# A change to a kernel

A Trainium2 kernel in raw Bass. Each change is traced through the code before it is run; then its result is given, and at the end why.

## The inputs

From the reference program:

~~~python
kernel_name = 'mk_gps_d1_gnn_r8_4f7cbd'
~~~

The reference program's inputs, by name, type and shape:

~~~text
x: float32 [6250, 256]
src: int32 [100000]
dst: int32 [100000]
edge_type_16: int32 [100000]
edge_weight1: float32 [100000, 1]
L0_gnn_weight: float32 [16, 256, 256]
L0_mix_Wqkv: float32 [256, 768]
L0_mix_Wproj: float32 [256, 256]
L0_mix_bproj: float32 [256]
L0_mix_ln_g: float32 [256]
L0_mix_ln_b: float32 [256]
L0_mix_Wg1: float32 [256, 64]
L0_mix_bg1: float32 [64]
L0_mix_Wg2: float32 [64, 256]
L0_mix_bg2: float32 [256]
L0_ffn_router_w: float32 [8, 256]
L0_ffn_w1: float32 [8, 256, 256]
L0_ffn_b1: float32 [8, 256]
L0_ffn_w2: float32 [8, 256, 256]
L0_ffn_b2: float32 [8, 256]
~~~

## The kernel

This version passes the check below. Parts that the changes do not touch are left out, as marked.

~~~python
import itertools
import math
from contextlib import ExitStack
import concourse.bass as bass
from concourse import mybir
ALU = mybir.AluOpType
ACT = mybir.ActivationFunctionType
AX = mybir.AxisListType
F32 = mybir.dt.float32
F32R = mybir.dt.float32r
I32 = mybir.dt.int32
U32 = mybir.dt.uint32
P = 128
# ... lines 14 to 25 left out
def gps_layer(nc, x, src, dst, rel, norm, Wr, Wqkv, Wproj, bproj, ln_g, ln_b, Wg1, bg1, Wg2, bg2,
              router_w, w1, b1, w2, b2, out):
    N, C = x.shape
    E = src.shape[0]
    R = Wr.shape[0]
    X = router_w.shape[0]
    G = Wg1.shape[1]
    NT = -(-N // P)
    TAIL = N - (NT - 1) * P
    NP = NT // 2
    CC = C // P
# ... lines 37 to 41 left out
    EARLY = 3
    CUT = 3
# ... lines 44 to 50 left out
    EB = 8
    ET = ER * EB
    EROW = EB * P
    K2 = 24
# ... lines 55 to 60 left out
    VW = P + 1
    KVW = C + CC * VW
    KEPT = K2
    REST = NT - KEPT
    GROUPS = -(-REST // 7)
    WC = 4
# ... lines 67 to 84 left out
    with ctx:
# ... lines 86 to 91 left out
        raw = sb("raw", [P, 2, CC * WC * C], F32)
# ... lines 93 to 99 left out
        ones = sb("ones", [P, P], F32)
# ... lines 101 to 111 left out
        flag = sb("flag", [1, 1], I32)
# ... lines 113 to 119 left out
        with ExitStack() as one:
# ... lines 121 to 131 left out
            with ExitStack() as early:
# ... lines 133 to 135 left out
                sk = sb("sk", [P, 2, KVW], F32, early)
# ... lines 137 to 153 left out
        bank = [ctx.enter_context(nc.psum_tensor(f"bank{b}", [P, 512], F32)) for b in range(8)]
        setup_at = itertools.count(GAP)
        def setup_raw(rows, *shape):
            n = math.prod(shape)
            at = next(setup_at)
            while at % 8 or at < setup_raw.end:
                at = next(setup_at)
# ... lines 161 to 184 left out
        kept = rs[:, 3584:3584 + CC * VW]
        kept3 = kept.rearrange("p (c w) -> p c w", c=CC)
        kmb1 = lnbb[:].rearrange("p c n -> p (c n)")
# ... lines 188 to 196 left out
        rel_raw = [xres[:, NT - 8 * (4 - n):NT - 8 * (3 - n), :].rearrange("p a c -> p (a c)") for n in range(4)]
# ... lines 198 to 219 left out
        cnt = small[:, 26:27]
# ... lines 221 to 240 left out
        rel_in = [sem(f"rel_in{n}") for n in range(4)]
        flag_ready = sem("flag_ready")
        raw_in = [sem(f"raw_in{b}") for b in range(2)]
# ... lines 244 to 249 left out
        w_lo = sem("w_lo")
# ... lines 251 to 268 left out
        hgt_hi = sem("hgt_hi")
        hgt_cp = sem("hgt_cp")
# ... lines 271 to 317 left out
        add_a = sem("add_a")
# ... lines 319 to 321 left out
        k1_pe, k1_dve, k1_shift, k1_exp, ctx1_mm, ctx1_add = (
            sem("kept_" + n) for n in ("pe", "dve", "shift", "exp", "mm", "add"))
        sk_in = [sem(f"sk_in{b}") for b in range(2)]
# ... lines 325 to 338 left out
        def apart(eng):
            eng.sem_inc(waited[eng_names.index(eng.engine)], 1)
        def first_phase_over(eng):
# ... lines 342 to 346 left out
            eng.wait_ge(add_a, 3 * NT)
# ... lines 348 to 351 left out
        ALL_ADDS = 3 * NT
# ... lines 353 to 360 left out
        def late_tile(k):
            return not isinstance(k, int) or k >= K2
        def copied(k, j):
            return (tbl_dve if j % 2 else tbl_act), 4 * k + j // 2 + 1
        def at(k, n):
            return isinstance(k, int) and k == n
        def early_pair(k, i):
            return (k - K2) // 2 if isinstance(k, int) else i - K2 // 2
# ... lines 369 to 375 left out
        def _(sp):
# ... lines 377 to 400 left out
            def stores(k, i, b):
                sp.wait_ge(xt_lo, k + 1)
                sp.dma_start(xt_d[bass.ds(k, 1)].rearrange("a p f -> (a p) f"),
# ... lines 404 to 416 stand in the diff
            def load_kept(k, i):
                if isinstance(k, int):
                    for b in range(2):
                        sp.wait_ge(kv_st[b], 16 * KEPT // 2)
                    sp.wait_ge(k1_pe, 2)
                else:
                    sp.wait_ge(ctx1_mm, early_pair(k, i))
                for h in range(2):
                    sp.dma_start(sk[:, h, :], kv_d[bass.ds(2 * early_pair(k, i) + h, 1)].rearrange("a p f -> (a p) f")
                                 ).then_inc(sk_in[h], 16)
            table_rows = table.rearrange("(k p r) c -> p k (r c)", p=P, r=R)
# ... lines 428 to 434 left out
            sp.wait_ge(sum_a, ER)
# ... lines 436 to 447 stand in the diff
                sp.dma_start(halves(xtp[:, 0:nt, :]), xt_d[bass.ds(2 * p, nt)].rearrange("a p f -> p a f")).then_inc(xtp_in, 16)
                sp.dma_start(halves(hgp[:, 0:nt, :]), hg_d[bass.ds(2 * p, nt)].rearrange("a p f -> p a f")).then_inc(xtp_in, 16)
            def store_pair(p, nt):
# ... lines 451 to 453 left out
                                 xres[:, bass.ds(2 * p, 2), :]).then_inc(out_st, 16)
# ... lines 455 to 460 stand in the diff
                store_pair(p - 2, 2)
# ... lines 462 to 467 left out
        def _(pool):
# ... lines 469 to 479 left out
            pool.memset(ones[:], 1.0).then_inc(consts, 1)
# ... lines 481 to 498 left out
            def roots(k):
                pool.wait_ge(var_ready, k + 1)
                apart(pool)
                pc.link(pool, pool.tensor_scalar(ve[:, 0:1], mva[:, k, 1:2], EPS, None, ALU.add))
# ... lines 503 to 508 left out
                pc.link(pool, pool.tensor_scalar(ve[:, 1:2], ve[:, 1:2], EPS, None, ALU.add))
                pool.tensor_tensor(s2a[:, k:k + 1], ve[:, 1:2], half[:, 0:1], ALU.pow).then_inc(s2_ready, 1)
            def add_bias(k):
                pool.wait_ge(xn_ready, k + 1)
                xk = xres[:, bass.ds(k, 1), :].rearrange("p a c -> p (a c)")
                pool.tensor_tensor(xk, xk, bpb[:], ALU.add).then_inc(bias_in, 1)
            def roots_ahead():
# ... lines 516 to 518 left out
                pc.link(pool, pool.tensor_scalar(vea[:], mva[:, K2:NT, 1], EPS, None, ALU.add))
# ... lines 520 to 522 left out
                pc.link(pool, pool.tensor_scalar(vea[:], vea[:], EPS, None, ALU.add))
# ... lines 524 to 530 left out
            def early_gathers(k, i, b, nxt):
                n = ROWS * EARLY
                for r in early_rows(k):
# ... lines 534 to 538 left out
                    for j in range(EARLY):
                        if nxt and r == ROWS - 1 and j == 1:
                            early_indices(*nxt)
                        at = b * n + r * EARLY + j
                        pool.indirect_dma_start(
                            ring_a[:, r * EARLY + j, :], None, table[0:LIMIT, :],
                            bass.IndirectOffsetOnAxis(ap=idxa[:, at:at + 1], axis=0)).then_inc(gath_a[r], 16)
# ... lines 546 to 566 left out
                early_gathers(2 * i, i, 0, (2 * i + 1, i, 1))
                early_gathers(2 * i + 1, i, 1, (2 * i + 2, i + 1, 0))
# ... lines 569 to 579 stand in the diff
                pool.wait_ge(far_init, 2)
                pool.affine_select(out=f_low, in_=f_low, compare_op=ALU.is_gt, fill=0.0, base=0,
# ... lines 582 to 589 left out
                with pool.Fori(0, ET) as t:
# ... lines 591 to 593 left out
                    pool.indirect_dma_start(stg[:, 0, :], None, table,
                                            bass.IndirectOffsetOnAxis(ap=f_i[:, 0:1], axis=0),
                                            bounds_check=NT * P * R - 1, oob_is_err=False).then_inc(far_in, 16)
# ... lines 597 to 611 left out
            def next_indices(i, half, rows):
                n = EB - EARLY
                at = half * 2 * n
                pool.tensor_copy(idxcur[:, at:at + rows * n].rearrange("p (r e) -> p r e", e=n),
                                 g3[:, bass.ds(4 * i + 2 * half, rows), EARLY:EB]).then_inc(idx_cur, 1)
            def gathers(i, groups):
                n = EB - EARLY
                for s in range(groups):
# ... lines 620 to 624 left out
                    for j in range(PART[s % 2]):
# ... lines 626 to 632 left out
                        at = s // 2 * n + (s % 2) * CUT + j
                        pool.indirect_dma_start(
                            stg[:, (s % 4) * SUP + j, :], None, table,
                            bass.IndirectOffsetOnAxis(ap=idxcur[:, at:at + 1], axis=0)
                            ).then_inc(gath[s % 4], 16)
            def roots2(p, nt):
                pool.wait_ge(var2_ready, 2 * p + nt)
                apart(pool)
                pc.link(pool, pool.tensor_scalar(ve[:, 0:nt], mv[:, 0:nt, 1], EPS, None, ALU.add))
# ... lines 642 to 650 left out
            gathers(NP, TAIL_GROUPS)
            roots2(NP - 1, 2)
# ... lines 653 to 665 stand in the diff
                else:
                    act.wait_ge(raw_in[n % 2], 32 * (n // 2 - 1))
                act.copy(wreg[:, HI, n % 4].rearrange("p c r o -> p (c r o)"),
                         rel_raw[n] if n < 4 else raw[:, n % 2, :]).then_inc(w_hi, 1)
            for n in range(4):
                load_chunk(n)
# ... lines 672 to 696 left out
            def tile_act(k, i, b, nxt, rows=(), begin=False):
# ... lines 698 to 719 left out
                if not isinstance(i, int) or i > 0:
                    act.wait_ge(hg_st[b], 16 * i)
                if not isinstance(i, int) or i > 0:
                    act.wait_ge(hgt_cp, k - 1)
                act.copy(hgt[b][:], bank[2][:, 0:P]).then_inc(hgt_hi, 1)
                if begin or rows and nxt:
                    early_high(*nxt, 0)
                table_out(k, 4)
                table_out(k, 6)
                if late_tile(k) and b == 1:
                    exps_kept(k, i)
            def exps_kept(k, i):
                for h in range(2):
                    act.wait_ge(k1_shift, 2 * early_pair(k, i) + h + 1)
                    act.activation(sk[:, h, 0:C], sk[:, h, 0:C], ACT.Exp).then_inc(k1_exp, 1)
            act.wait_ge(wkv_in, 16)
            act.copy(wkvg[:, HI, :, 0:2 * C], wkv_raw[:]).then_inc(setup_act, 1)
            split_hi(0)
            act.wait_ge(dve_chain, WG1_READY)
# ... lines 739 to 742 left out
            for n in range(1, 4):
                split_hi(n)
# ... lines 745 to 774 left out
                    act.activation(slot[:, n, 0:C], slot[:, n, 0:C], ACT.Exp).then_inc(k_exp, 1)
            def beside(i, s):
# ... lines 777 to 798 stand in the diff
                S = 8 * i + s
# ... lines 800 to 803 left out
                at = EB * (4 * i + s // 2) + EARLY + (s % 2) * CUT
                for j in range(n):
                    act.activation(mh[:, (s % 2) * CUT + j, :], stg[:, (s % 4) * SUP + j, :], ACT.Copy,
                                   scale=nrm[:, bass.ds(at + j, 1)]).then_inc(msg_hi, 1)
# ... lines 808 to 867 left out
        def _(dve):
# ... lines 869 to 879 left out
            for b in range(2):
                for c in range(CC):
                    dve.memset(kvs[b][:, C + c * VW + P:C + c * VW + VW], 1.0)
            dve.memset(kmax[:], -3.0e38)
            dve.wait_ge(cleared, 2)
            def edge_words():
                dve.wait_ge(edges_in, 16 * 16)
                ch.inc(dve.scalar_tensor_tensor(out=words[0][:, 0:EROW], in0=src_r, scalar=float(R), in1=rel_r,
                                                op0=ALU.mult, op1=ALU.add))
                ch.inc(dve.tensor_copy(words[0][:, EROW:2 * EROW], dst_r))
                ch.link(dve, dve.tensor_scalar(known, src_r, float(KNOWN * P), None, ALU.is_lt))
                dve.tensor_tensor_scan(rank, known, known, 0.0, ALU.add, ALU.max).then_inc(edges_used, 1)
            def key_value_low():
                dve.wait_ge(setup_act, 1)
                ch.inc(dve.tensor_tensor(wkvg[:, LO, :, 0:2 * C], wkv_raw[:], halves(wkvg[:, HI, :, 0:2 * C]),
                                         ALU.subtract))
# ... lines 896 to 914 left out
            def late_weights_low():
# ... lines 916 to 921 left out
                dve.tensor_tensor(wproj[:, LO], wp_raw[:], halves(wproj[:, HI]), ALU.subtract).then_inc(proj_lo, 1)
            def split_lo(n):
                dve.wait_ge(w_hi, n + 1)
                dve.tensor_tensor(wreg[:, LO, n % 4].rearrange("p c r o -> p (c r o)"),
                                  rel_raw[n] if n < 4 else raw[:, n % 2, :],
                                  halves(wreg[:, HI, n % 4].rearrange("p c r o -> p (c r o)")),
                                  ALU.subtract).then_inc(w_lo, 1)
# ... lines 929 to 938 left out
            def normalise(k, i, b):
# ... lines 940 to 946 left out
                dve.tensor_scalar(xn[b][:], xres[:, bass.ds(k, 1), :].rearrange("p a c -> p (a c)"),
                                  mva[:, bass.ds(k, 1), :].rearrange("p a c -> p (a c)")[:, 0:1],
                                  rstda[:, bass.ds(k, 1)], ALU.subtract, ALU.mult).then_inc(xn_ready, 1)
# ... lines 950 to 958 left out
            def xt_low(k, b):
                dve.wait_ge(xt_hi, k + 1)
                dve.tensor_tensor(xt[b][:, LO].rearrange("p c n -> p (c n)"), bank[1][:, 0:C],
                                  halves(xt[b][:, HI].rearrange("p c n -> p (c n)")), ALU.subtract).then_inc(xt_lo, 1)
            pt = Tally(part)
            def partition_keep(n):
                s, nb = 1 << n, EROW >> n + 1
                before = rank.rearrange("p (b h r) -> p b h r", h=2, r=s)[:, :, 0, s - 1:s].to_broadcast([ER, nb, s])
                pt.link(dve, dve.tensor_tensor(
                    keep_t.rearrange("p (b r) -> p b r", r=s), before,
                    falling[0:ER, EROW // 2 - s:EROW // 2].unsqueeze(1).to_broadcast([ER, nb, s]), ALU.add))
# ... lines 970 to 980 left out
            def columns_out(w):
                dve.wait_ge(cols_pe, w + 1)
                for h in range(2):
# ... lines 984 to 987 left out
                    elif w == 1:
                        ins = dve.tensor_tensor(d3[:, :, js], got, loq[:].unsqueeze(2).to_broadcast([P, ER, 4]),
                                                ALU.subtract)
# ... lines 991 to 993 left out
            def outside(n):
# ... lines 995 to 1000 left out
                elif n == 2:
                    pt.link(dve, dve.scalar_tensor_tensor(out=mask, in0=dpr[:], scalar=WIN - 1.0, in1=mask,
                                                          op0=ALU.is_gt, op1=ALU.add))
# ... lines 1004 to 1007 left out
                elif n == 4:
                    pt.link(dve, dve.tensor_reduce(cnt, mask, AX.X, ALU.add))
                    pt.link(dve, dve.tensor_tensor(dsl3, d3, loq3, ALU.add))
                elif n == 5:
                    pt.link(dve, dve.scalar_tensor_tensor(out=dsl, in0=dsl, scalar=-float(FAR), in1=mask,
                                                          op0=ALU.add, op1=ALU.mult))
                    pt.link(dve, dve.tensor_scalar(dsl, dsl, float(FAR), None, ALU.add))
                    assert pt.n == FAR_MASKED
                elif n == 6:
                    pt.link(dve, dve.scalar_tensor_tensor(out=dpr[:], in0=mask, scalar=-10.0 * PAD_DST, in1=dpr[:],
                                                          op0=ALU.mult, op1=ALU.add))
# ... lines 1019 to 1043 left out
            def early_prepare(k, i, b, r):
# ... lines 1045 to 1052 left out
                for j in range(EARLY):
                    dve.wait_ge(hi_a, EARLY * q + j + 1)
                    dve.scalar_tensor_tensor(out=ml_a[:, m + j, :], in0=ring_a[:, r * EARLY + j, :],
                                             scalar=nrm[:, bass.ds(EB * q + j, 1)], in1=halves(mh_a[:, m + j, :]),
                                             op0=ALU.mult, op1=ALU.subtract).then_inc(lo_a, 1)
            def early_add(k, i, b, r):
# ... lines 1059 to 1062 left out
                if not isinstance(k, int) or q > 0:
                    dve.wait_ge(add_a, early_adds(k, i, b, r) - (1 if r % 2 else 2))
                for lo, hi, d in window_parts(r % 2):
                    if isinstance(k, int) and not 0 <= t + d < NT:
                        continue
                    xk = xres[lo:hi, bass.ds(t + d, 1), :].rearrange("p a c -> p (a c)")
                    dve.tensor_tensor(xk, bank[7 * (r % 2)][lo:hi, 0:C], xk, ALU.add).then_inc(add_a, 1)
            def tile_dve(k, i, b, tall, nxt, rows=(), begin=False):
                plain = not late_tile(k)
# ... lines 1072 to 1080 stand in the diff
                    dve.wait_ge(hg_act, k)
                dve.scalar_tensor_tensor(out=hgn[:, 0, :], in0=bank[2][:, 0:G], scalar=s2a[:, bass.ds(k, 1)], in1=g1b[:],
                                         op0=ALU.mult, op1=ALU.add).then_inc(hg_pre, 1)
# ... lines 1084 to 1087 left out
                if 0 in rows:
                    early_add(k, i, b, 0)
                if at(k, K2):
                    dve.wait_ge(k1_pe, 2)
                    dve.tensor_copy(kmb1, bank[7][:, 0:C]).then_inc(k1_dve, 1)
                if 2 in rows:
                    early_prepare(k, i, b, 2)
                table_out(k, 1)
                if 1 in rows:
                    early_add(k, i, b, 1)
                if 3 in rows:
                    early_prepare(k, i, b, 3)
                table_out(k, 3)
                if plain:
                    ahead(k, 1)
                if nxt:
                    xt_low(nxt[0], nxt[2])
                dve.wait_ge(kv_cp, 2 * k + 2)
                if not isinstance(k, int) or k > 0:
                    dve.wait_ge(kmax_up, k)
                dve.tensor_tensor(kmax[0:tall], kmax[0:tall], kvs[b][0:tall, 0:C], ALU.max).then_inc(kmax_up, 1)
                dve.wait_ge(hgt_hi, k + 1)
                dve.tensor_tensor(hgt[b][G:2 * G, :], bank[2][G:2 * G, 0:P], halves(hgt[b][G:2 * G, :]),
                                  ALU.subtract).then_inc(hgt_cp, 1)
                if 2 in rows:
                    early_add(k, i, b, 2)
# ... lines 1114 to 1119 stand in the diff
                    early_add(k, i, b, 3)
                if late_tile(k) and b == 1:
                    for h in range(2):
                        dve.wait_ge(sk_in[h], 16 * early_pair(k, i) + 16)
                        if isinstance(k, int) and h == 0:
                            dve.wait_ge(k1_dve, 4)
                        dve.tensor_tensor(sk[:, h, 0:C], sk[:, h, 0:C], kmb1, ALU.subtract).then_inc(k1_shift, 1)
                table_out(k, 7)
                if plain:
                    ahead(k, 3)
# ... lines 1130 to 1135 stand in the diff
                    for c in range(CC):
                        dve.tensor_scalar(dg1[:, c * P:(c + 1) * P], ident[:], kcol1[:, c:c + 1], None,
                                          ALU.mult).then_inc(k1_dve, 1)
# ... lines 1139 to 1147 left out
            dve.wait_ge(w_lo, 4)
# ... lines 1149 to 1154 left out
            tile_dve(K2 + 1, K2 // 2, 1, P, (K2 + 2, K2 // 2 + 1, 0), rows)
            with dve.Fori(K2 // 2 + 1, NP) as i:
# ... lines 1157 to 1165 stand in the diff
                ins.then_inc(k_shift_diag, 1)
            dve.wait_ge(kmb_mm, 1)
            ch.link(dve, dve.tensor_copy(dg[:], bank[1][:, 0:C]))
            dve.tensor_tensor(fade, kcol1, kcol, ALU.subtract).then_inc(k1_dve, 1)
            def shifts(g):
                for n in range(len(group(g))):
                    dve.wait_ge(kv_in[n], 16 * g + 16)
                    dve.tensor_tensor(slot[:, n, 0:C], slot[:, n, 0:C], dg[:], ALU.subtract).then_inc(k_shift, 1)
                if g == 0:
                    fade_kept()
            def fade_kept():
                dve.wait_ge(k1_exp, KEPT + 1)
                dve.wait_ge(ctx1_add, KEPT // 2 + 1)
                for c in range(CC):
                    ch.inc(dve.tensor_scalar(kmax[:, c * P:(c + 1) * P], kept3[:, c, 0:P], fade[:, c:c + 1], None,
# ... lines 1181 to 1188 stand in the diff
                fch = Tally(dve_chain)
                with dve.Fori(0, ET) as t:
# ... lines 1191 to 1194 left out
                    dve.tensor_scalar(f_turn, ones[:], dcol, None, ALU.mult).then_inc(far_turn, 1)
# ... lines 1196 to 1198 left out
                    fch.link(dve, dve.tensor_reduce(f_dup, f_turn, AX.X, ALU.add))
                    dve.scalar_tensor_tensor(out=f_i[:, 2:3], in0=f_dup, scalar=float(FAR), in1=dcol,
                                             op0=ALU.mult, op1=ALU.add).then_inc(far_uniq, 1)
# ... lines 1202 to 1206 left out
                    dve.tensor_tensor(stg[:, 2, :], bank[7][:, 0:C], stg[:, 1, :], ALU.add).then_inc(far_sum, 1)
                with dve.Fori(0, NT) as k:
                    dve.wait_ge(far_ld, 16 * k + 16 * (NT + 3))
                    xk = xres[:, bass.ds(k, 1), :]
                    dve.tensor_tensor(xk, xk, stg[:, 3:4, :], ALU.add).then_inc(far_x, 1)
# ... lines 1212 to 1214 left out
            def SELECT(i, s, groups):
# ... lines 1216 to 1221 left out
                at = EB * (4 * i + s // 2) + EARLY + (s % 2) * CUT
                dve.tensor_tensor(sel[:, (s % 2) * CUT:(s % 2) * CUT + n, :],
                                  edge_window(s // 2 % 2).unsqueeze(1).to_broadcast([P, n, P]),
                                  dpr[:, bass.ds(at, n)].unsqueeze(2).to_broadcast([P, n, P]),
                                  ALU.is_equal).then_inc(sel_done, 1)
            def MSGS(i, s, groups):
                if s >= groups:
                    return
                at = EB * (4 * i + s // 2) + EARLY + (s % 2) * CUT
                done = (EB - EARLY) * (4 * i + s // 2) + (s % 2) * CUT
                for j in range(PART[s % 2]):
                    m = (s % 2) * CUT + j
                    dve.wait_ge(msg_hi, done + j + 1)
                    dve.scalar_tensor_tensor(out=ml[:, m, :], in0=stg[:, (s % 4) * SUP + j, :],
                                             scalar=nrm[:, bass.ds(at + j, 1)], in1=halves(mh[:, m, :]),
                                             op0=ALU.mult, op1=ALU.subtract).then_inc(msg_lo, 1)
            def adds(i, u):
# ... lines 1239 to 1241 left out
                for a, b, t in window_parts(u % 2):
# ... lines 1243 to 1245 left out
                    dve.tensor_tensor(xk, bank[u % 2][a:b, 0:C], xk, ALU.add).then_inc(edge_add, 1)
# ... lines 1247 to 1256 left out
            def GATE(p, nt):
# ... lines 1258 to 1260 left out
                dve.scalar_tensor_tensor(out=cols2(ogf, n), in0=cols2(gate, n), scalar=1.0,
                                         in1=cols2(bank[4][:], n), op0=ALU.add, op1=ALU.mult).then_inc(og_dve, 1)
            def GATE_LOW(p, nt):
                dve.wait_ge(og_hi, p + 1)
                dve.tensor_tensor(og[:, LO, :, 0:nt * P], cols2(ogf, nt * P),
                                  halves(og[:, HI, :, 0:nt * P]), ALU.subtract).then_inc(og_lo, 1)
            def STATS(p, nt):
                xp = xres[:, bass.ds(2 * p, nt), :]
                dve.wait_ge(proj_mm, p + 1)
                dve.wait_ge(edge_add, ALL_ADDS if isinstance(p, int) and p == NP else adds_before(p + 1, 1))
                ch.link(dve, dve.tensor_tensor(xp, bank[4][:].rearrange("p (a c) -> p a c", a=2)[:, 0:nt], xp, ALU.add))
# ... lines 1272 to 1278 left out
            def MEAN(p, nt):
# ... lines 1280 to 1282 left out
                dve.tensor_scalar(rst1[:, 0:nt], rstd[:, 0:nt], 1.0, None, ALU.add).then_inc(shift_dve, 1)
            def TURN_LOW(p, nt):
                dve.wait_ge(tt_hi, p + 1)
                dve.tensor_tensor(tt[:, LO, :, 0:nt * P], cols2(bank[5][:], nt * P),
                                  halves(tt[:, HI, :, 0:nt * P]), ALU.subtract).then_inc(tt_lo, 1)
            def TOP(p, nt):
                dve.wait_ge(logit_mm, p + 1)
                got = bank[5][:, 0:nt * 2 * X].rearrange("p (a h e) -> p a e h", a=nt, h=2)
                ch.link(dve, dve.tensor_reduce(lg[:, 0:nt], got, AX.X, ALU.add))
# ... lines 1292 to 1296 left out
                dve.tensor_tensor(dlt[:, 0:nt], top[:, 0:nt, 0], top[:, 0:nt, 1], ALU.subtract).then_inc(gap_dve, 1)
                for a in range(nt):
                    ch.inc(dve.max_index(smallu[:, a, :], top[:, a, :], lg[:, a, :]))
            def COMB(p, nt):
# ... lines 1301 to 1316 left out
                dve.tensor_tensor(comb[:, 0:nt], cb2[:, 0:nt], lg[:, 0:nt], ALU.add).then_inc(comb_dve, 1)
            def COMB_LOW(p, nt):
                dve.wait_ge(c3_hi, p + 1)
                dve.tensor_tensor(c3[:, 0:nt, 1, 0:X], comb[:, 0:nt], halves(c3[:, 0:nt, 0, 0:X]),
                                  ALU.subtract).then_inc(c3_lo, 1)
            def BIAS2_ADD(p, nt):
# ... lines 1323 to 1325 left out
                dve.tensor_tensor(xp, bank[4][:].rearrange("p (a c) -> p a c", a=2)[:, 0:nt], xp,
                                  ALU.add).then_inc(b2_add, 1)
            def LOW(p, nt, e):
                n = nt * P
                dve.wait_ge(h_hi, X * p + e + 1)
                dve.tensor_tensor(ht[e % 2][:, LO, :, 0:n], cols2(hf[e % 2], n),
                                  halves(ht[e % 2][:, HI, :, 0:n]), ALU.subtract).then_inc(h_lo, 1)
            def ADD(p, nt, e):
# ... lines 1334 to 1341 left out
                for a in range(nt):
                    xk = xres[:, bass.ds(2 * p + a, 1), :].rearrange("p a c -> p (a c)")
                    dve.scalar_tensor_tensor(out=xk, in0=bank[6 + e % 2][:, a * C:(a + 1) * C],
                                             scalar=comb[:, a, e:e + 1], in1=xk, op0=ALU.mult,
                                             op1=ALU.add).then_inc(y_add, 1)
            def finish_context():
                ch.link(dve, dve.memset(ctxbd[:], 0.0))
                dve.wait_ge(ctx_mm, REST)
                for c in range(CC):
                    ch.inc(dve.tensor_tensor(rden[:, c:c + 1], bank[2 + c][:, P:P + 1], kden[:, c:c + 1], ALU.add))
                    ch.inc(dve.tensor_tensor(kmax[:, c * P:(c + 1) * P], bank[2 + c][:, 0:P], kmax[:, c * P:(c + 1) * P],
                                             ALU.add))
# ... lines 1354 to 1360 left out
            def query_low():
                dve.wait_ge(wqc_high, 1)
                dve.scalar_tensor_tensor(out=wqc[:, LO].rearrange("p c n -> p (c n)"), in0=bank[4][:], scalar=0.5,
                                         in1=halves(wqc[:, HI].rearrange("p c n -> p (c n)")), op0=ALU.mult,
                                         op1=ALU.subtract).then_inc(wqc_done, 1)
            def slot_of(i, s, groups, p1, n1, p2, n2):
                if not isinstance(i, int) and s == 0:
                    ch.n = ch.base + CHAIN2 * (i - 2)
                if isinstance(i, int):
                    if i == 0 and s < GROUPS:
                        shifts(s)
                    if i == 0 and s in SPLITS:
                        split_lo(4 + SPLITS.index(s))
# ... lines 1374 to 1387 left out
        def _(pe):
# ... lines 1389 to 1394 left out
            def gate_bias():
# ... lines 1396 to 1398 left out
                pe.matmul(bank[5][:, 0:G], ones[0:1, :], bg1r, start=False, stop=True).then_inc(setup_pe, 1)
# ... lines 1400 to 1406 left out
            def three(dst, stat, mov, k0=0, chunks=CC):
                n = 0
                for c in range(chunks):
                    for a, b in PASSES:
                        mm = pe.matmul(dst, stat(a, c), mov(b, c), start=(n == 0), stop=(n == 3 * chunks - 1))
# ... lines 1412 to 1420 left out
            def relations(k, b, j):
# ... lines 1422 to 1424 left out
                if isinstance(k, int) and k == 0:
                    pe.wait_ge(w_lo, j // 2 + 1)
# ... lines 1427 to 1437 left out
            def early_sums(k, i, b, r):
                q = early_row(k, i, b, r)
                if r >= 2 or not isinstance(k, int) or k > K2:
                    pe.wait_ge(add_a, early_adds(k, i, b, r) - 3)
                pe.wait_ge(selected_a, q + 1)
                for j in range(EARLY):
                    m = (r % 2) * EARLY + j
                    pe.wait_ge(lo_a, EARLY * q + j + 1)
                    pe.matmul(bank[7 * (r % 2)][:, 0:C], sel_a[:, m, :], mh_a[:, m, :], start=(j == 0), stop=False)
                    mm = pe.matmul(bank[7 * (r % 2)][:, 0:C], sel_a[:, m, :], ml_a[:, m, :], start=False,
                                   stop=(j == EARLY - 1))
                mm.then_inc(sum_a, 1)
            def contexts_kept(k, i):
                n = early_pair(k, i)
                pe.wait_ge(k1_exp, 2 * n)
                pe.wait_ge(ctx1_add, n)
                for c in range(CC):
                    for h in range(2):
                        mm = pe.matmul(bank[2][:, P + c * VW:P + (c + 1) * VW], sk[:, h, c * P:(c + 1) * P],
                                       sk[:, h, C + c * VW:C + (c + 1) * VW], start=(h == 0), stop=(h == 1))
                mm.then_inc(ctx1_mm, 1)
            def tile_pe(k, i, b, nxt, rows=()):
                pe.wait_ge(xt_lo, k + 1)
# ... lines 1461 to 1468 stand in the diff
                three(bank[2][:, 0:G], lambda a, c: xt[b][:, a, c, :],
# ... lines 1470 to 1472 left out
                for j in range(8):
                    if j % 2 == 0 and j // 2 in rows:
                        if at(k, K2) and j == 0:
                            pe.wait_ge(k1_dve, 1)
# ... lines 1477 to 1484 stand in the diff
                    relations(k, b, j)
# ... lines 1486 to 1501 left out
            with pe.Fori(K2 // 2 + 1, NP) as i:
# ... lines 1503 to 1511 stand in the diff
            pe.wait_ge(k_shift_diag, 2)
            pe.matmul(bank[1][:, 0:C], ones[:], dg[:], start=True, stop=True).then_inc(kmb_mm, 1)
            def contexts(g):
                for n, k in enumerate(group(g)):
                    pe.wait_ge(k_exp, SLOTS * g + n + 1)
                    rows = TAIL if k == NT - 1 else P
                    for c in range(CC):
                        mm = pe.matmul(bank[2 + c][:, 0:VW], slot[0:rows, n, c * P:(c + 1) * P],
                                       slot[0:rows, n, C + c * VW:C + (c + 1) * VW],
# ... lines 1521 to 1529 left out
            def SUMS(i, s, groups):
# ... lines 1531 to 1537 left out
                done = (EB - EARLY) * (4 * i + u) + (s % 2) * CUT
                for j in range(PART[s % 2]):
                    m = (s % 2) * CUT + j
                    pe.wait_ge(msg_lo, done + j + 1)
# ... lines 1542 to 1577 left out
            def LOGIT(p, nt):
                pe.wait_ge(tt_lo, p + 1)
                for a in range(nt):
                    at = a * 2 * X
                    for c in range(CC):
                        pe.matmul(bank[5][:, at:at + 2 * X], tt[:, HI, c, a * P:(a + 1) * P],
                                  rwh[:, c].rearrange("p h e -> p (h e)"), start=(c == 0), stop=False)
                    for c in range(CC):
                        mm = pe.matmul(bank[5][:, at:at + X], tt[:, LO, c, a * P:(a + 1) * P], rwh[:, c, HI, :],
# ... lines 1587 to 1604 left out
            def LAYER1(p, nt, e):
# ... lines 1606 to 1610 left out
                for v in range(CC):
                    mm = three(bank[2 + e % 2][:, v * 256:v * 256 + n],
                               lambda a, c: wreg[:, a, e // WC, c, e % WC, v * P:(v + 1) * P],
                               lambda h, c: tt[:, h, c, 0:n])
                mm.then_inc(h_mm, 1)
            def LAYER2(p, nt, e):
                pe.wait_ge(h_lo, X * p + e + 1 + BEGUN)
                pe.wait_ge(y_add, 2 * X * p + (nt * (e - 1) if e else -2) + AHEAD)
                for a in range(nt):
                    mm = three(bank[6 + e % 2][:, a * C:(a + 1) * C], lambda h, c: ht[e % 2][:, h, c, a * P:(a + 1) * P],
                               lambda h, c: wreg[:, h, 2 + e // WC, c, e % WC, :])
                mm.then_inc(y_mm, 1)
            def slot_of(i, s, groups, p1, n1, p2, n2):
                if isinstance(i, int):
                    if i == 0 and s < GROUPS:
                        contexts(s)
                    if (i, s) == (1, 6):
                        pe.wait_ge(w_lo, 8)
                in_slot(i, s, groups, p1, n1, p2, n2, SUMS=SUMS, OUT=OUT, GATES=GATES, PROJ=PROJ, TURN=TURN,
# ... lines 1630 to 1637 stand in the diff
                    pe.transpose(bank[6][:, 0:P], f_turn, ident[:]).then_inc(far_row, 1)
                    pe.wait_ge(far_msg, t + 1)
                    pe.matmul(bank[7][:, 0:C], f_same, stg[:, 3, :], start=True, stop=True).then_inc(far_mm, 1)
            pe.wait_ge(add_a, ALL_ADDS)
            run(pe, slot_of, NP, TAIL_GROUPS)
WG1_READY = 9
# ... lines 1644 to 1650 stand in the diff
    ("-COMB_LOW", "*SELECT", "-ADD 0", "-LOW 2", "*MSGS", "+GATE_ACT", "+GATE", "-LAYER1 3", "-LAYER2 1", "+GATE_HI", "*SUMS"),
    ("-ADD 1", "*SELECT", "-LOW 3", "*MSGS", "+GATE_LOW", "*WINDOW", "-LAYER1 4", "-LAYER2 2", "*SUMS", "+PROJ",
# ... lines 1653 to 1709 left out
~~~

## The check

Each version is built for the chip and then run in the instruction-level simulator with its race detector on. The run must end, and the outputs must be finite and agree with the reference within bounds. A version can fail by a data race, a semaphore race, a deadlock, NaN or inf, wrong values, a read of memory that it has not written, or a refusal by the build. The simulator fills memory that was never written with NaN and refuses most reads of bytes that still belong to an earlier tile. The race detector takes semaphore waits and drains, with what follows from them, as order. Queue order serves between TensorE's matmuls and transposes, except in the row-tile case below; on another engine it does not order a compute instruction's write after an earlier compute instruction's read, whatever the distance. It also counts as data races, when nothing orders them, two engines on one PSUM bank and 32-partition quadrant, reads included; two matmuls from different row tiles of one tiling mode into one bank and quadrant; and two Pool instructions in which different Q7 cores both read or both write the same 16 partitions, the cores being counted from each operand's start partition. A wait on an engine's compute instruction covers its earlier compute instructions. Most reads of SBUF or PSUM bytes last written under another tensor's name are refused, padding included.

## Change 1, to the kernel above

~~~diff
--- before.py
+++ after.py
@@ -404,13 +404,13 @@
                              halves(xt[b][:].rearrange("p h c n -> p (h c n)"))).then_inc(xt_st[b], 16)
                 sp.wait_ge(kv_cp, 2 * k + 2)
                 sp.dma_start(kv_d[bass.ds(k, 1)].rearrange("a p f -> (a p) f"), kvs[b][:]).then_inc(kv_st[b], 16)
-                if late_tile(k) and b == 0 and not at(k, NT - 1):
-                    load_kept(k, i)
                 for h in range(PIECES):
                     sp.wait_ge(*copied(k, 2 * h))
                     sp.wait_ge(*copied(k, 2 * h + 1))
                     sp.dma_start(table_rows[:, bass.ds(k, 1), h * R // PIECES * C:(h + 1) * R // PIECES * C].rearrange(
                         "p a f -> p (a f)"), stage[:, h, :]).then_inc(tbl_st[h], 16)
+                    if h == 2 and late_tile(k) and b == 0 and not at(k, NT - 1):
+                        load_kept(k, i)
                     if h == 1:
                         sp.wait_ge(hgt_cp, k + 1)
                         sp.dma_start(hg_d[bass.ds(k, 1)].rearrange("a p f -> (a p) f"), halves(hgt[b][:])).then_inc(hg_st[b], 16)
@@ -436,12 +436,26 @@
             sp.wait_ge(ctx1_mm, KEPT // 2)
             sp.wait_ge(kv_st[0], 16 * (NP + 1))
             sp.wait_ge(kv_st[1], 16 * NP)
-            for g in range(GROUPS):
+            def load_chunk(n):
+                w = (w1, w2)[n // 2 - 2]
+                for c in range(CC):
+                    sp.dma_start(raw[:, n % 2, :].rearrange("p (c r o) -> p c r o", c=CC, r=WC)[:, c],
+                                 w[WC * (n % 2):WC * (n % 2) + WC].rearrange("r (c p) o -> p c r o", p=P)[:, c]
+                                 ).then_inc(raw_in[n % 2], 16)
+            def load_group(g):
                 for n, k in enumerate(group(g)):
                     if g:
                         sp.wait_ge(ctx_mm, SLOTS * (g - 1) + n + 1)
                     sp.dma_start(slot[:, n, :], kv_d[k]).then_inc(kv_in[n], 16)
+            load_group(0)
             first_phase_over(sp)
+            load_group(1)
+            load_chunk(4)
+            load_group(2)
+            sp.wait_ge(k1_dve, 6)
+            load_chunk(5)
+            for g in range(3, GROUPS):
+                load_group(g)
             def load_pair(p, nt):
                 if not isinstance(p, int) or p > 0:
                     sp.wait_ge(proj_mm, p)
@@ -455,6 +469,9 @@
                 else:
                     sp.dma_start(out[(NT - 1) * P:N, :], xres[0:TAIL, NT - 1, :]).then_inc(out_st, 16)
             load_pair(0, 2)
+            for n in range(4, 6):
+                sp.wait_ge(w_lo, n + 1)
+                load_chunk(n + 2)
             load_pair(1, 2)
             with sp.Fori(2, NP) as p:
                 load_pair(p, 2)
@@ -569,11 +586,11 @@
             early_gathers(NT - 3, NP - 1, 0, (NT - 2, NP - 1, 1))
             early_gathers(NT - 2, NP - 1, 1, (NT - 1, NP, 0))
             early_gathers(NT - 1, NP, 0, None)
+            pool.wait_ge(flag_ready, 1)
+            far = pool.value_load(flag[0:1, 0:1], min_val=0, max_val=NT * P * R)
             first_phase_over(pool)
             for h in range(PIECES):
                 pool.wait_ge(tbl_st[h], 16 * NT)
-            pool.wait_ge(flag_ready, 1)
-            far = pool.value_load(flag[0:1, 0:1], min_val=0, max_val=NT * P * R)
             with pool.If(far > 0):
                 pool.memset(stg[:, 0:3, :], 0.0).then_inc(far_init, 1)
                 pool.memset(f_low, 1.0).then_inc(far_init, 1)
@@ -653,13 +670,11 @@
             roots2(NP, 1)
         @block.scalar
         def _(act):
-            chunks = [Wr[WC * n:WC * n + WC] for n in range(4)] + \
-                     [w[WC * n:WC * n + WC] for w in (w1, w2) for n in range(2)]
             def load_chunk(n):
-                place, done = (rel_raw[n], rel_in[n]) if n < 4 else (raw[:, n % 2, :], raw_in[n % 2])
                 for c in range(CC):
-                    act.dma_start(place.rearrange("p (c r o) -> p c r o", c=CC, r=WC)[:, c],
-                                  chunks[n].rearrange("r (c p) o -> p c r o", p=P)[:, c]).then_inc(done, 16)
+                    act.dma_start(rel_raw[n].rearrange("p (c r o) -> p c r o", c=CC, r=WC)[:, c],
+                                  Wr[WC * n:WC * n + WC].rearrange("r (c p) o -> p c r o", p=P)[:, c]
+                                  ).then_inc(rel_in[n], 16)
             def split_hi(n):
                 if n < 4:
                     act.wait_ge(rel_in[n], 32)
@@ -777,22 +792,15 @@
                 if i == 0 and s < GROUPS:
                     exps(s)
                 if i == 0 and s in SPLITS:
-                    n = 4 + SPLITS.index(s)
-                    split_hi(n)
-                    if n < 6:
-                        act.wait_ge(w_lo, n + 1)
-                        load_chunk(n + 2)
+                    split_hi(4 + SPLITS.index(s))
                 if (i, s) == (1, 6):
                     act.wait_ge(w_lo, 8)
             def query_high():
                 act.wait_ge(setup_pe, 5)
                 act.mul(wqc[:, HI].rearrange("p c n -> p (c n)"), bank[4][:], 0.5).then_inc(wqc_high, 1)
             first_phase_over(act)
-            load_chunk(4)
             act.wait_ge(k1_dve, 5)
             act.activation(fade, fade, ACT.Exp).then_inc(k1_exp, 1)
-            act.wait_ge(k1_dve, 6)
-            load_chunk(5)
             def MSGS(i, s, groups):
                 if s >= groups:
                     return
@@ -1072,9 +1080,6 @@
                 if 1 in rows:
                     early_prepare(k, i, b, 1)
                 dve.wait_ge(hg_mm, k + 1)
-                if late_tile(k) and b == 0 and not at(k, K2):
-                    dve.wait_ge(ctx1_add, early_pair(k, i))
-                    dve.tensor_tensor(kept, kept, bank[2][:, P:P + CC * VW], ALU.add).then_inc(ctx1_add, 1)
                 if plain:
                     dve.wait_ge(s2_ready, k + 1)
                 if not isinstance(k, int) or k > 0:
@@ -1114,6 +1119,10 @@
                 if begin or rows and nxt:
                     early_prepare(*nxt, 0)
                 table_out(k, 5)
+                if late_tile(k) and b == 0 and not at(k, K2):
+                    dve.wait_ge(ctx1_mm, early_pair(k, i))
+                    dve.wait_ge(ctx1_add, early_pair(k, i))
+                    dve.tensor_tensor(kept, kept, bank[2][:, P:P + CC * VW], ALU.add).then_inc(ctx1_add, 1)
                 if plain:
                     ahead(k, 2)
                 if 3 in rows:
@@ -1130,6 +1139,7 @@
                 if at(k, K2 - 1):
                     dve.memset(kept, 0.0).then_inc(ctx1_add, 1)
                     dve.wait_ge(k1_pe, 1)
+                    dve.tensor_copy(flag[:], bank[0][0:1, C:C + 1]).then_inc(flag_ready, 1)
                     dve.tensor_reduce(kcol1, bank[0][:, 0:C].rearrange("p (c n) -> p c n", c=CC), AX.X,
                                       ALU.max).then_inc(k1_dve, 1)
                     dve.wait_ge(k1_dve, 1)
@@ -1157,9 +1167,10 @@
                 tile_dve(2 * i, i, 0, P, (2 * i + 1, i, 1), rows)
                 tile_dve(2 * i + 1, i, 1, P, (2 * i + 2, i + 1, 0), rows)
             tile_dve(NT - 1, NP, 0, TAIL, None, early_rows(NT - 1))
+            dve.wait_ge(flag_ready, 1)
+            far = dve.value_load(flag[0:1, 0:1], min_val=0, max_val=NT * P * R)
             first_phase_over(dve)
             dve.wait_ge(setup_pe, 4)
-            dve.tensor_copy(flag[:], bank[2][0:1, C:C + 1]).then_inc(flag_ready, 1)
             ch.link(dve, dve.tensor_reduce(kcol, bank[2][:, 0:C].rearrange("p (c n) -> p c n", c=CC), AX.X, ALU.max))
             for c in range(CC):
                 ins = dve.tensor_scalar(dg[:, c * P:(c + 1) * P], ident[:], kcol[:, c:c + 1], None, ALU.mult)
@@ -1181,8 +1192,6 @@
                                              ALU.mult))
                 ch.link(dve, dve.tensor_tensor(kden.unsqueeze(2), kept3[:, :, P:VW], fade.unsqueeze(2), ALU.mult))
                 dve.sem_inc(k1_dve, 1)
-            dve.wait_ge(flag_ready, 1)
-            far = dve.value_load(flag[0:1, 0:1], min_val=0, max_val=NT * P * R)
             with dve.If(far > 0):
                 dve.wait_ge(far_init, 3)
                 dve.wait_ge(far_ld, 16 * (NT + 2))
@@ -1461,8 +1470,6 @@
                 three(bank[1][:], lambda a, c: xt[b][:, a, c, :], lambda h, c: wkvg[:, h, c, 0:2 * C]).then_inc(kv_mm, 1)
                 if not isinstance(k, int) or k > 0:
                     pe.wait_ge(hgt_cp, k)
-                if late_tile(k) and b == 0 and not at(k, K2):
-                    contexts_kept(k, i)
                 if at(k, K2):
                     pe.wait_ge(k1_dve, 1 + CC)
                     pe.matmul(bank[7][:, 0:C], ones[:], dg1, start=True, stop=True).then_inc(k1_pe, 1)
@@ -1477,8 +1484,11 @@
                         if at(k, K2) and j == 2:
                             pe.wait_ge(k1_dve, 2 + CC)
                         early_sums(k, i, b, j // 2)
+                    if j == 4 and late_tile(k) and b == 0 and not at(k, K2):
+                        contexts_kept(k, i)
                     if at(k, K2 - 1) and j == 7:
                         pe.wait_ge(kmax_up, K2)
+                        pe.matmul(bank[0][0:1, C:C + 1], cnt, ones[:, 0:1], start=True, stop=True)
                         for c in range(CC):
                             mm = pe.transpose(bank[0][:, c * P:(c + 1) * P], kmax[:, c * P:(c + 1) * P], ident[:])
                         mm.then_inc(k1_pe, 1)
@@ -1503,9 +1513,10 @@
                 tile_pe(2 * i, i, 0, (2 * i + 1, 1), rows)
                 tile_pe(2 * i + 1, i, 1, (2 * i + 2, 0), rows)
             tile_pe(NT - 1, NP, 0, None, early_rows(NT - 1))
+            pe.wait_ge(flag_ready, 1)
+            far = pe.value_load(flag[0:1, 0:1], min_val=0, max_val=NT * P * R)
             pe.wait_ge(kmax_up, NT)
             pe.wait_ge(hgt_cp, NT)
-            pe.matmul(bank[2][0:1, C:C + 1], cnt, ones[:, 0:1], start=True, stop=True)
             for c in range(CC):
                 mm = pe.transpose(bank[2][:, c * P:(c + 1) * P], kmax[:, c * P:(c + 1) * P], ident[:])
             mm.then_inc(setup_pe, 1)
@@ -1630,8 +1641,6 @@
                         LOGIT=LOGIT, COMBT=COMBT, BIAS2=BIAS2, LAYER1=LAYER1, LAYER2=LAYER2)
                 if isinstance(i, int) and (i, s) == (0, 5):
                     query_context()
-            pe.wait_ge(flag_ready, 1)
-            far = pe.value_load(flag[0:1, 0:1], min_val=0, max_val=NT * P * R)
             with pe.If(far > 0):
                 with pe.Fori(0, ET) as t:
                     pe.wait_ge(far_turn, t + 1)
@@ -1644,7 +1653,7 @@
 MIXW_READY = WG1_READY + 1
 FAR_MASKED = 30 + 8
 CHAIN2 = 15
-SPLITS = (2, 3, 5, 6)
+SPLITS = (3, 4, 6, 7)
 SLOTS_OF_PAIR = (
     ("-WEIGHT", "*SELECT", "-LOW 1", "*MSGS", "*WINDOW", "-COMB", "-COMB_HI", "-LAYER1 2", "-LAYER2 0", "*SUMS", "+OUT",
      "+GATES"),
~~~

### Trace

1. The hunks, in order.
 - SP `stores`: `load_kept` moves behind piece `h == 2` (`sk`, `sk_in`, `ctx1_mm`).
 - SP after the tiles: `load_group`, and `load_chunk(4..7)` taken over from the scalar engine (`raw`, `raw_in`, `k1_dve`, `w_lo`).
 - Pool: `flag_ready` wait and `value_load` go before `first_phase_over`.
 - ACT: chunks 4 to 7 are no longer issued there.
 - DVE `tile_dve`: the `kept` add over `bank[2][:, P:P + CC * VW]` moves from just behind `hg_mm` to behind `table_out(k, 5)`, with a new `ctx1_mm` wait.
 - DVE at K2-1: `flag` copied from `bank[0][0:1, C:C + 1]`; DVE `value_load` earlier.
 - PE: `contexts_kept` moves to `j == 4`; the `cnt` matmul moves to bank 0 at K2-1; `value_load` earlier. For ACT and DVE, `SPLITS` becomes (3, 4, 6, 7).

2. SP `load_kept`, does it cycle? For k = 26, `early_pair` is 13 - 12 = 1, so it waits `ctx1_mm >= 1`. PE increments that in tile 26 at `j == 4`. Before it, SP waits `copied(k, 4)` and `copied(k, 5)`. These follow later PE work in the same tile, so the `ctx1_mm` wait adds nothing blocking. PE's contexts need `k1_exp >= 2` and `ctx1_add >= 1`. The first comes from `exps_kept` in tile 25 and the second from the memset at K2-1. No cycle.

3. The counts of `ctx1_add`. The memset gives 1. In tile 26 DVE waits `ctx1_mm >= 1` and `ctx1_add >= 1`, then adds, giving 2. In tile 28 PE waits `ctx1_add >= 2`, which is met. The value sequence agrees, and `fade_kept` still finds KEPT // 2 + 1 = 13 after pairs 1 to 12, provided that the last late tile brings pair 12. That count is the passing code's and is unaltered.

4. Chunks on SP. `load_chunk(4)` comes after `first_phase_over(sp)`, as its ACT counterpart did. `load_chunk(5)` waits `k1_dve >= 6`: one reduce, two diagonals, `kmb1`, `fade`, then the `dve.sem_inc(k1_dve, 1)` in `fade_kept`, so 6 is right. `fade_kept` runs at the end of `shifts(0)`, which needs only group 0, loaded first. Chunks 6 and 7 wait `w_lo` 5 and 6, the low halves of chunks 4 and 5, so the raw buffers are free. The single issuer keeps `raw_in` at 32 then 64, as `split_hi` expects for n // 2 - 1. This closes.

5. Flag. `cnt` is multiplied on PE after `wait_ge(kmax_up, K2)`. The matmul writes column C of bank 0 and the transposes write columns 0 to C-1. DVE waits `k1_pe >= 1`, incremented by the last transpose; TensorE matmuls complete in order, so the flag column is written by then. Whether `cnt` is final by then depends on the left-out `ahead`. The copy to `flag` increments `flag_ready`, on which Pool, DVE and PE wait before `value_load`. No fault shows.

6. The moved `kept` add: who next writes bank 2 after it? Before the change the add stood ahead of the `hgn` read on DVE. Hence the later `hgt_cp` increment of the same tile covered it. Now the DVE order in a tile is `kmax_up`, `hgt_cp`, `early_add` row 2, `table_out(k, 5)`, then the add. Anything PE writes to bank 2 must therefore wait on something later than `hgt_cp`.

7. Middle trip, k = 26 then 27. PE starts tile 27 with `pe.wait_ge(xt_lo, k + 1)`, that is 28. DVE's `xt_low(nxt...)` gives that in tile 26, before `hgt_cp`. Next is `three(bank[1]...)`, then `pe.wait_ge(hgt_cp, k)`, 27, given by DVE in tile 26 before the add. Then `three(bank[2][:, 0:G], ...)` writes bank 2 on all quadrants. The removed `contexts_kept` carried `ctx1_add`, but it only runs for b == 0, so it could not help tile 27. At `j == 6` of tile 26 `early_sums` row 3 waits on `lo_a` (from `early_prepare` 3) and on `add_a` of earlier rows; both precede the add on DVE. The tail of `tile_pe` is partly left out, so the case to take is the last tile: behind its `tile_pe` call all of PE's waits up to the transposes are printed.

8. Last tile, k = NT - 1, b = 0, late and not K2, so the add runs there. DVE order: `kmax_up` reaches NT, `hgt_cp` reaches NT, `table_out(k, 5)`, then
 `dve.tensor_tensor(kept, kept, bank[2][:, P:P + CC * VW], ALU.add)`.
 After `tile_pe(NT - 1, ...)` PE does `wait_ge(flag_ready, 1)` (met since tile 23), `wait_ge(kmax_up, NT)`, `wait_ge(hgt_cp, NT)`, then `pe.transpose(bank[2][:, c * P:(c + 1) * P], kmax...)`. With C = 256 the transposes write columns 0 to 255; the add reads columns 128 to 385. The bytes themselves overlap at 128 to 255, on the same partitions.

9. Could another wait close it? `kmax_up` and `hgt_cp` are both incremented before the add, and a wait covers no later instruction of the signalling engine. PE has no printed `first_phase_over`, and `pe.wait_ge(add_a, ALL_ADDS)` stands far below. The `ctx1_add` increment of this tile is waited for only in DVE's `fade_kept`. The wait by DVE on `ctx1_mm` orders the read after the contexts, not before the transposes. So nothing printed orders PE's write behind the DVE read. The Trainium skill's PSUM page says two engines on one bank and quadrant at once collide, and that hardware does not arbitrate.

10. A second place: PE's `contexts_kept` at `j == 4` writes bank 2 while the `bank[2][:, 0:P]` transpose may be under read by ACT's `hgt` copy. The PE line that makes that transpose is left out, so this place stays open and is not needed.

11. Forecast. The waits, counts and loads balance, so a hang is unlikely. The fault met first is an unordered DVE read of bank 2 against PE writes: the next tile's `three(bank[2]...)`, and, with all waits behind the last `tile_pe` call printed, the final `kmax` transposes. The race detector should report it.

Verdict before the run: it fails with a data race (chance of passing: 7 in 100).

### Result

The version failed with a data race.

~~~text
PsumBankConflict: PSUM bank conflict (core 0): Activation READ(bank2) and the earlier PE WRITE(bank2) both use PSUM bank 2, partitions 0-31, and nothing orders them: the earlier instruction is PE instruction #1787 and engine Activation is only synchronized with PE instructions through #1777.
Prior Instruction I-9545 :  PE Matmult out=[dt.float32@bank2_set+257:[[512, 128], [1, 129]]] in=[dt.float32@sk_set+899:[[1028, 128], [1, 129]], dt.float32@sk_set+642:[[1028, 128], [1, 128]]] start_tensor_calc=False stop_tensor_calc=True tile_size=(128, 128) tile_position=(0, 0)  update:S[kept_mm]++1
Current Instruction I-3092 : ACT TensorCopy wait:S[hgt_cp]>=R[Activation_tmp_3008] out=[dt.float32r@hgt0_set:[[128, 128], [1, 128]]] in=[dt.float32@bank2_set:[[512, 128], [1, 128]]]  update:S[hgt_hi]++1
~~~

## Trying a fix

Activation's `act.copy(hgt[b][:], bank[2][:, 0:P])` reads bank 2 while PE #1787, the last matmul of `contexts_kept`, writes columns 257 to 385. Activation is ordered only behind PE #1777. Change 1 moved `contexts_kept` to `j == 4`, behind the turn that feeds this copy; its waits, `k1_exp` and `ctx1_add`, cover no reader of that turn. Step 10 left this place open. DVE waits `hgt_hi`, reads the bank, then increments `hgt_cp`, so PE must wait `hgt_cp >= k + 1` there, which covers both readers. Steps 6 to 9 hold as a second slip: the `kept` add now follows `hgt_cp`, so PE also needs `ctx1_add` before the odd late tile's `bank[2][:, 0:G]` write and before the final `kmax` transposes. Waits keep both moves.

~~~diff
--- before.py
+++ after.py
@@ -1471,4 +1471,6 @@
                 if not isinstance(k, int) or k > 0:
                     pe.wait_ge(hgt_cp, k)
+                if late_tile(k) and b == 1:
+                    pe.wait_ge(ctx1_add, early_pair(k, i) + 1)
                 if at(k, K2):
                     pe.wait_ge(k1_dve, 1 + CC)
@@ -1486,4 +1488,5 @@
                         early_sums(k, i, b, j // 2)
                     if j == 4 and late_tile(k) and b == 0 and not at(k, K2):
+                        pe.wait_ge(hgt_cp, k + 1)
                         contexts_kept(k, i)
                     if at(k, K2 - 1) and j == 7:
@@ -1518,4 +1521,5 @@
             pe.wait_ge(kmax_up, NT)
             pe.wait_ge(hgt_cp, NT)
+            pe.wait_ge(ctx1_add, early_pair(NT - 1, NP) + 1)
             for c in range(CC):
                 mm = pe.transpose(bank[2][:, c * P:(c + 1) * P], kmax[:, c * P:(c + 1) * P], ident[:])
~~~

Both readers of the turned tile now precede the context matmuls, and each `kept` add precedes the next write of bank 2. The count is 1 from the memset plus one per pair, so tile 27 waits for 2. The new risk is a cycle at `j == 4`: DVE's `hgt_cp` needs `xt_low` of the next tile. Its PE transposes likely stand earlier, since Activation's printed tail behind the `hgt` copy holds no such copy. A hidden fault in the chunk loads is the other risk. Chance of passing: 80 in 100.

The patched version passed the check.

The run confirms the three waits together, not each alone, and no cycle arose at `j == 4`, where the forecast had guessed at left-out lines. The patch cures the fault; it was not run on a chip. Both moves stay. At `j == 4` of the even late tiles with `contexts_kept`, PE now waits for ACT's copy and for all that DVE does up to `hgt_cp`, `xt_low` and the `kmax` step included.

## Why change 1 failed

The check's rule decides: two engines on one PSUM bank and quadrant need an order, whatever the columns.

Before the change, `contexts_kept` stood directly behind `pe.wait_ge(hgt_cp, k)`, so the previous tile's ACT copy was finished. This tile's copy waited for later PE work, which covered the contexts.

A chip can be harmed: the Trainium skill's PSUM page says that such accesses collide even at disjoint columns, raise `PSUM_COLLISION` and mostly give colliding readers wrong data.

The trace in hindsight. The forecast of a data race was right. It rested on another pair: steps 6 to 9 built it on the DVE add, while the reported pair is the one that step 10 set aside.

Step 10 set aside as "not needed" the very pair that was reported. It is right that the place of the left-out transpose decides it: behind `j == 4`, ACT's wait on it would have covered the contexts. The message settles that it did not. Step 11 is false in "The fault met first is an unordered DVE read": the first report is ACT's read against PE's context matmul.

The DVE fault of steps 7 and 8 was never reported by itself, and step 7 partly rests on the left-out tail of `tile_pe`. The patched version orders it with the two `ctx1_add` waits: `early_pair(k, i) + 1` in odd late tiles, and one more than the last pair's number before the final transposes.

To carry over. When a matmul into a shared PSUM bank moves later within a tile, check every other engine's reads and writes of that bank in the same quadrants, other columns included: an order that came only from PE issuing the matmul before the awaited instruction is lost once the matmul stands behind it.
